# A change to a kernel

A Trainium2 kernel in raw Bass. Each change is traced through the code before it is run; then its result is given, and at the end why.

## The inputs

From the reference program:

~~~python
kernel_name = 'mk_gnn_ffn_d2_gnn_r32_93c08c'
~~~

The reference program's inputs, by name, type and shape:

~~~text
x: float32 [3125, 256]
src: int32 [50000]
dst: int32 [50000]
edge_attr_3: float32 [50000, 3]
L0_gnn_Wp1: float32 [256, 256]
L0_gnn_bp1: float32 [256]
L0_gnn_Wm1: float32 [256, 512]
L0_gnn_bm1: float32 [256]
L0_gnn_Wm2: float32 [256, 512]
L0_gnn_bm2: float32 [256]
L0_gnn_Wm3: float32 [256, 512]
L0_gnn_bm3: float32 [256]
L0_gnn_ln2_g: float32 [256]
L0_gnn_ln2_b: float32 [256]
L0_gnn_ln3_g: float32 [256]
L0_gnn_ln3_b: float32 [256]
L0_ffn_Wg: float32 [256, 8]
L0_ffn_bg: float32 [8]
L0_ffn_W1: float32 [8, 256, 1024]
L0_ffn_b1: float32 [8, 1024]
L0_ffn_W2: float32 [8, 1024, 256]
L0_ffn_b2: float32 [8, 256]
L1_gnn_W: float32 [256, 256]
L1_gnn_a_src: float32 [8, 32]
L1_gnn_a_dst: float32 [8, 32]
L1_gnn_edge_W: float32 [256, 3]
L1_gnn_edge_b: float32 [256]
L1_gnn_bias: float32 [256]
L1_ffn_gate_w: float32 [256, 16]
L1_ffn_gate_b: float32 [16]
L1_ffn_w1: float32 [16, 256, 512]
L1_ffn_w2: float32 [16, 256, 512]
L1_ffn_w3: float32 [16, 512, 256]
~~~

## The kernel

This version passes the check below. Parts that the changes do not touch are left out, as marked.

~~~python
from contextlib import ExitStack, contextmanager
import concourse.bass as bass
from concourse import mybir
ALU = mybir.AluOpType
ACT = mybir.ActivationFunctionType
AX = mybir.AxisListType
F32 = mybir.dt.float32
BF16 = mybir.dt.bfloat16
I32 = mybir.dt.int32
U32 = mybir.dt.uint32
P = 128
N = 3125
# ... lines 13 to 17 left out
D = 256
H = 8
HD = D // H
# ... lines 21 to 23 left out
TILES = 416
# ... lines 25 to 34 left out
    def __init__(self, eng, sem, at=0):
# ... lines 36 to 88 left out
    g.before = g.sb("before", [P, 1])
# ... lines 90 to 95 left out
def constants(g):
    nc = g.nc
    g.ident = g.sb("ident", [P, P])
# ... lines 99 to 104 left out
    g.ramp = g.sb("ramp", [P, P])
# ... lines 106 to 112 left out
    with nc.Block() as block:
        @block.gpsimd
        def _(pool):
            pool.memset(g.ident[:], 0.0).then_inc(zero_done, 1)
# ... lines 117 to 120 left out
            pool.affine_select(out=g.head_of[:, 0:D].rearrange("p (h d) -> p h d", h=H),
                               in_=g.head_of[:, 0:D].rearrange("p (h d) -> p h d", h=H), compare_op=ALU.not_equal, fill=1.0,
                               base=0, pattern=[[-1, H], [0, HD]], channel_multiplier=1)
            pool.affine_select(out=g.head_of[:, D:], in_=g.head_of[:, D:], compare_op=ALU.not_equal, fill=1.0,
                               base=0, pattern=[[-1, H]], channel_multiplier=1)
            pool.affine_select(out=g.ident[:], in_=g.ident[:], compare_op=ALU.not_equal, fill=1.0,
# ... lines 127 to 129 left out
            pool.iota(g.ramp[:], pattern=[[1, P]], base=0, channel_multiplier=0,
# ... lines 131 to 140 left out
        def _(dve):
            dve.wait_ge(tri_done, 2)
            dve.memset(g.onesb[:], 1.0)
            dve.tensor_copy(g.identb[:], g.ident[:])
            dve.tensor_copy(g.belowb[:], g.below[:])
            dve.wait_ge(ramp_done, 1)
            dve.tensor_scalar(g.node_base[:], g.ramp[:], float(NB), None, ALU.mult)
            dve.tensor_copy(g.rampb[:], g.ramp[:])
# ... lines 149 to 157 left out
class LayerWeights:
# ... lines 159 to 188 left out
        for at in range(0, self.PLANES, 32):
# ... lines 190 to 198 left out
    def turn_first(self, pe, ps, turned):
        for k in range(2):
            for o in range(2):
                end = pe.transpose(ps[:, k, o * P:(o + 1) * P], self.raw[self.FIRST][:, o, k * P:(k + 1) * P],
                                   self.g.ident[:])
# ... lines 204 to 209 left out
    def load_later(self, act):
# ... lines 211 to 213 left out
        for j, n in enumerate(("a_src", "a_dst")):
            for h in range(H):
                at = h * HD
                act.dma_start(self.by_head[at % P:at % P + HD, at // P, j * H + h:j * H + h + 1],
                              w["L1_gnn_" + n][h, :].unsqueeze(1), allow_slow_non_contiguous=True)\
                   .then_inc(self.vectors, 16)
        pairs = [(g.row[n][:], w[n].rearrange("(a n) -> a n", a=1)) for n in self.ROWS]
        pairs += [(g.wide[n][:], w[n].rearrange("(a n) -> a n", a=1).broadcast_to([P, D])) for n in self.SPREAD]
        for n, (matrix, bias) in self.gates.items():
            pairs += [(g.w[n][:], matrix.rearrange("(k p) e -> p k e", p=P)),
                      (g.wide[n][:], bias.rearrange("(a n) -> a n", a=1).broadcast_to([P, matrix.shape[1]]))]
        for j in range(9):
            pairs += [(g.encode_raw[3 * j:3 * j + 3, :], w["L1_gnn_edge_W"].rearrange("o f -> f o"))]
        pairs += [(g.encode_raw[27:30, :], w["L1_gnn_edge_b"].rearrange("(a n) -> a n", a=1).broadcast_to([3, D]))]
# ... lines 228 to 230 left out
    def copy_later(self, act):
        g = self.g
        for j, (n, k) in enumerate(self.blocks):
            act.wait_ge(self.turned, j + 1)
            out, turned = g.w[n][:, k, 0:D], self.ps[j % 2][:, 0:D]
            if n == "L1_gnn_W":
                out = g.w[n][:, k, 0:D + H].rearrange("p (h l) -> p h l", h=H)[:, :, 0:HD]
# ... lines 238 to 242 left out
        act.copy(g.w["L1_gnn_W"][:, :, HD:D + H:HD + 1], folded[:, :, 1, :]).then_inc(self.copied, 1)
    def turn_later(self, pe):
        pe.wait_ge(self.loaded, 16 * len(self.LATER))
        for j, (n, k) in enumerate(self.blocks):
            if j >= 2:
                pe.wait_ge(self.copied, j - 1)
            for o in range(2):
                end = pe.transpose(self.ps[j % 2][:, o * P:(o + 1) * P], self.raw[n][:, o, k * P:(k + 1) * P],
                                   self.g.ident[:])
# ... lines 252 to 260 left out
class EdgeCount:
# ... lines 262 to 282 left out
    def hot(self, dve, n):
# ... lines 284 to 287 left out
        dve.tensor_tensor(self.hot_a[:, h, :, :], self.part_b[:, cols].unsqueeze(2).broadcast_to([P, U, P]),
                          self.g.rampb[:].unsqueeze(1).broadcast_to([P, U, P]), ALU.is_equal).then_inc(self.hot_done, 1)
        dve.tensor_tensor(self.hot_b[:, h, :, :], self.col_b[:, cols].unsqueeze(2).broadcast_to([P, U, NB]),
                          self.g.rampb[:, 0:NB].unsqueeze(1).broadcast_to([P, U, NB]),
                          ALU.is_equal).then_inc(self.hot_done, 1)
# ... lines 293 to 312 left out
class NodeCount:
    U = 7
    HALVES = EC // U
    def __init__(self, g, ctx):
# ... lines 317 to 319 left out
        self.step, self.hot = sb("step", [P, 2, self.U, P], BF16), sb("hot", [P, 2, self.U, NB], BF16)
# ... lines 321 to 334 left out
    def steps(self, act, n):
# ... lines 336 to 340 left out
        for u in range(U):
            last = act.activation(self.step[:, n % 2, u, :], self.g.ramp[:], ACT.Sign,
                                  bias=self.part[:, U * n + u:U * n + u + 1], scale=1.0)
        last.then_inc(self.stepped, 1)
    def hots(self, dve, n):
# ... lines 346 to 350 left out
        dve.tensor_tensor(self.hot[:, n % 2, :, :], self.col_b[:, U * n:U * (n + 1)].unsqueeze(2).broadcast_to([P, U, NB]),
                          self.g.rampb[:, 0:NB].unsqueeze(1).broadcast_to([P, U, NB]),
                          ALU.is_equal).then_inc(self.hot_done, 1)
    def add_up(self, pe, ps):
        U, g = self.U, self.g
        for n in range(self.HALVES):
            pe.wait_ge(self.hot_done, n + 1)
            pe.wait_ge(self.stepped, n + 1)
            for u in range(U):
                end = pe.matmul(ps[:, 0:NB], self.step[:, n % 2, u, :], self.hot[:, n % 2, u, :],
# ... lines 361 to 382 left out
class Tiles:
    QUART = TILES // 4
    def __init__(self, g):
        self.g = g
        g.tile_src = g.sb("tile_src", [P, TILES], I32)
        g.tile_node = g.sb("tile_node", [P, TILES])
# ... lines 389 to 417 left out
    def windows_act(self, act):
# ... lines 419 to 424 left out
        act.dma_start(self.ends[0:self.QUART, :], self.upto[P - 1:P - 1 + P * (NB - 1):P].rearrange("(a n) -> a n", a=1)
                      .broadcast_to([self.QUART, NB - 1]), allow_slow_non_contiguous=True).then_inc(self.ends_loaded, 16)
# ... lines 427 to 431 left out
        act.dma_start(self.windows[1:EC, 5 * P:5 * P + 1], self.linear[0, P - 1:EPAD - 1:P].unsqueeze(1),
# ... lines 433 to 456 left out
    def windows_dve(self, dve):
# ... lines 458 to 460 left out
        ch.link(dve.scalar_tensor_tensor(out=self.ends[q, :], in0=self.ends[q, :], scalar=1.0, in1=g.ramp[q, 0:NB - 1],
                                         op0=ALU.add, op1=ALU.add))
        ch.link(dve.tensor_tensor(self.past[q], self.index[q, :].unsqueeze(2).broadcast_to([self.QUART, 4, NB - 1]),
                                  self.ends[q, :].unsqueeze(1).broadcast_to([self.QUART, 4, NB - 1]), ALU.is_ge))
# ... lines 465 to 467 left out
        ch.link(dve.tensor_scalar(self.node[:], g.ramp[:, 0:NB], g.first_node[:, 0:1], None, ALU.add))
# ... lines 469 to 489 left out
        self.goes_wide, self.row, self.end = sb("goes_wide", [P, 4, P]), sb("row", [P, 4]), sb("end", [P, 2, 4])
# ... lines 491 to 494 left out
    def tables_dve(self, dve):
        g, q, n = self.g, slice(0, self.QUART), self.QUART
        ch = self.ch = Chain(dve, self.chain)
        W = g.edge_window
        dst, before = W[q, :, 0:P], W[q, :, 5 * P]
        dve.wait_ge(self.q.sem, self.q.at(64))
        ch.link(dve.tensor_scalar(self.first_node[q], self.block[q], float(P), None, ALU.mult))
        ch.link(dve.tensor_tensor(self.local[q], dst, self.first_node[q].unsqueeze(2).broadcast_to([n, 4, P]), ALU.subtract))
# ... lines 503 to 512 left out
        ch.link(dve.tensor_tensor(self.comes[q], W[q, :, 0], before, ALU.is_equal))
        ch.mark(dve.tensor_tensor(self.comes[q], self.comes[q], self.within[q, :, 0], ALU.mult))
        ch.link(dve.tensor_tensor(self.one[q], self.local[q, :, 0], self.local[q, :, P - 1], ALU.is_equal))
# ... lines 516 to 522 left out
        dve.tensor_tensor(self.goes_wide[q], g.ones[q].unsqueeze(1).broadcast_to([n, 4, P]),
                          self.goes[q].unsqueeze(2).broadcast_to([n, 4, P]), ALU.mult).then_inc(self.goes_ready, 1)
# ... lines 525 to 533 left out
    def take_dve(self, dve):
# ... lines 535 to 540 left out
        dve.tensor_copy(by_tile(g.tile_node), turned()).then_inc(self.taken, 1)
        dve.wait_ge(self.turned, 3)
        dve.tensor_scalar(by_tile(g.goes_on), turned(), -1.0, BIG, ALU.add, ALU.mult).then_inc(self.taken, 1)
    def tables_pe(self, pe):
# ... lines 545 to 547 left out
        for k in range(4):
            end = pe.transpose(out(k), g.edge_window[0:n, k, P:2 * P], g.ident[0:n, 0:n])
        end.then_inc(self.turned, 1)
        pe.wait_ge(self.taken, 1)
        for k in range(4):
            end = pe.transpose(out(k), self.local[0:n, k, :], g.ident[0:n, 0:n])
# ... lines 554 to 556 left out
        for k in range(4):
            end = pe.matmul(out(k), self.goes_wide[0:n, k, :], g.ident[0:n, 0:n], start=True, stop=True)
# ... lines 559 to 570 left out
def prologue(g, src, dst, attr, x, w, weights_ctx, table):
# ... lines 572 to 586 left out
    with ExitStack() as ctx:
# ... lines 588 to 590 left out
        with ExitStack() as load_ctx:
# ... lines 592 to 598 left out
            with nc.Block() as block:
                @block.sync
                def _(sp):
                    sp.wait_ge(filled, 3)
                    load_rows(sp, dst_i, dst, 1, dst_loaded)
                    for a, b in ((0, 112), (112, P - 1)):
                        sp.dma_start(next_i[a:b, :], dst[(a + 1) * EC:b * EC + 1:EC].unsqueeze(1),
                                     allow_slow_non_contiguous=True).then_inc(dst_loaded, 16)
                        sp.dma_start(before_i[a + 1:b + 1, :], dst[(a + 1) * EC - 1:b * EC:EC].unsqueeze(1),
# ... lines 608 to 678 left out
def place_edges(g, ctx):
# ... lines 680 to 709 left out
    with nc.Block() as block:
        @block.tensor
        def _(pe):
            unsorted = pe.value_load(g.unsorted[0:1, 0:1], min_val=0, max_val=1)
            with pe.If(unsorted > 0):
                counting.add_up(pe, ps_count)
                pe.wait_ge(start_ready, 1)
                pe.matmul(ps_seen[:, 0:NB], g.ident[:], start[:], start=True, stop=True).then_inc(seen_ready, 1)
                def step(c, k, last=False):
                    hot, hot_col = hot_a[:, k, :], hot_b[:, k, :]
                    pe.wait_ge(turned_copied, c + 1)
                    pe.transpose(ps_hotT[:, k % 2, 0:P], hot, g.identb[:]).then_inc(turned, 1)
# ... lines 722 to 731 left out
                    pe.matmul(ps_seen[:, 0:NB], hot, hot_col, start=False, stop=True,
# ... lines 733 to 756 left out
        def _(dve):
            unsorted = dve.value_load(g.unsorted[0:1, 0:1], min_val=0, max_val=1)
            with dve.If(unsorted > 0):
                counting.split(dve)
                for n in range(counting.HALVES):
                    counting.hot(dve, n)
# ... lines 763 to 768 left out
                with dve.Fori(0, ROUNDS) as i:
                    dve.wait_ge(seen_ready, U * i + 1)
                    dve.tensor_tensor(hot_a[:], part_base[:, ds(U * i, U)].unsqueeze(2).broadcast_to([P, U, P]),
                                      g.node_base[:].unsqueeze(1).broadcast_to([P, U, P]), ALU.is_equal).then_inc(hot_ready, 1)
                    dve.tensor_tensor(hot_b[:], col[:, ds(U * i, U)].unsqueeze(2).broadcast_to([P, U, NB]),
                                      g.ramp[:, 0:NB].unsqueeze(1).broadcast_to([P, U, NB]), ALU.is_equal)\
# ... lines 775 to 815 left out
def first_layer(g, x_loaded, first_loaded, table):
# ... lines 817 to 828 left out
    with ExitStack() as ctx:
# ... lines 830 to 838 left out
        with nc.Block() as block:
            @block.vector
            def _(dve):
# ... lines 842 to 871 left out
                ch.mark(dve.tensor_tensor(keep[:, 1:EC], dst[:, 1:EC], dst[:, 0:EC - 1], ALU.is_equal))
                ch.link(dve.tensor_tensor(goes_on[:], dst[:, EC - 1:EC], g.before[:], ALU.is_equal))
                ch.mark(dve.tensor_scalar(g.keep_neg[:], keep[:], -1.0, BIG, ALU.add, ALU.mult))
                ch.mark(dve.tensor_scalar(goes_on_row[:], g.ones[:], goes_on[:, 0:1], None, ALU.mult))
                ch.mark(dve.tensor_scalar(in_first[:], dst, dst[:, 0:1], None, ALU.is_equal))
                ch.link(dve.tensor_tensor(g.carry_in_neg[:], dst[:, 0:1], g.before[:], ALU.is_equal))
# ... lines 878 to 909 left out
            def _(pe):
                pe.wait_ge(first_loaded, 64)
                weights.turn_first(pe, ps_w, weights_turned)
                def turn(b):
# ... lines 914 to 916 left out
                    for j in range(2):
                        end = pe.transpose(ps_t[:, b % BANKS, j * P:(j + 1) * P], g.cur[:, b, j * P:(j + 1) * P], g.ident[:])
# ... lines 919 to 935 left out
                pe.matmul(ps_w[:, 0, 0:P], goes_on_row[:], g.ident[:], start=True, stop=True).then_inc(cont_turned, 1)
# ... lines 937 to 1016 left out
def pool_layer(g, name, table, states, x, weights, bias, product, residual, out, next_table=None, moments=False, first=False, windows=False, tables=False):
# ... lines 1018 to 1043 left out
    with ExitStack() as ctx:
# ... lines 1045 to 1061 left out
        with nc.Block() as block:
# ... lines 1063 to 1191 left out
            def _(pe):
                def turn(b):
                    if b >= 2:
                        pe.wait_ge(x_copied, b - 1)
                    for j in range(2):
                        end = pe.transpose(ps_x[:, b % 2, j * P:(j + 1) * P], x[:, b, j * P:(j + 1) * P], g.ident[:])
# ... lines 1198 to 1218 left out
                for j in range(2):
                    end = pe.transpose(ps_t[:, j * P:(j + 1) * P], state[:, (EC - 1) % U, j * P:(j + 1) * P], g.ident[:])
                end.then_inc(turned, 1)
                pe.wait_ge(carried, 1)
                for j in range(2):
                    end = pe.transpose(ps_c[:, j * P:(j + 1) * P], runs[:, j, 0:P], g.ident[:])
                end.then_inc(turned, 1)
                def turn_best(b):
# ... lines 1227 to 1229 left out
                    for j in range(2):
                        end = pe.transpose(ps_x[:, b % BANKS, j * P:(j + 1) * P], best[:, b % R, j * P:(j + 1) * P], g.ident[:])
# ... lines 1232 to 1268 left out
def dense(g, name, x, weights, width, out, table=None, relu_bias=None, x_table=None):
# ... lines 1270 to 1274 left out
    with ExitStack() as ctx:
# ... lines 1276 to 1278 left out
        with nc.Block() as block:
            @block.tensor
            def _(pe):
                def turn(b):
                    if b >= BANKS:
                        pe.wait_ge(copied, b - BANKS + 1)
                    for j in range(2):
                        last = pe.transpose(ps_t[:, b % BANKS, j * P:(j + 1) * P], x[:, b, j * P:(j + 1) * P], g.ident[:])
# ... lines 1287 to 1334 left out
def attention(g, name, table, states, x, bias):
    nc = g.nc
    B, PAIRS, QUADS = 8, 4, 2
    BATCHES = TILES // B
    W, A, L = D + 2 * H, D + H, HD + 1
    QUART, SLOTS = TILES // 4, 3 * B
# ... lines 1341 to 1348 left out
    scan_chain, argued, raised, tops_cut, back_turned, parts_in = (sem("scan_chain"), sem("argued"), sem("raised"),
                                                                   sem("tops_cut"), sem("back_turned"), sem("parts_in"))
    weighed, hot_built, summed, evicted = sem("weighed"), sem("hot_built"), sem("summed"), sem("evicted")
    states_stored = [sem(f"states_stored{k}") for k in range(2)]
    to_dve, to_pe, to_act, to_pool, tail, used_rows = (sem("to_dve"), sem("to_pe"), sem("to_act"), sem("to_pool"),
                                                       sem("tail"), sem("used_rows"))
    ends_turned, joined, share_chain, argued_chain = sem("ends_turned"), sem("joined"), sem("share_chain"), sem("argued_chain")
    got = g.dma_counts[0:6]
    ends_got, firsts_got, firsts_stored = g.dma_counts[6], g.dma_counts[7], g.dma_counts[8]
    last_got = g.dma_counts[0:2 * R]
    quads = TILES // 4
    at_quad = lambda k: (got[k % 6], 64 * (k // 6 + 1))
    for k in range(6):
        got[k].made = 64 * len(range(k, quads, 6))
    ends_got.made, firsts_got.made, firsts_stored.made = 64, 64, 64
    states_v = states.rearrange("(t j) f -> j t f", j=P)
    slots = lambda first, n: slice(first % SLOTS, first % SLOTS + n)
    with ExitStack() as ctx:
        sb = lambda n, s, d=F32: g.sb(name + "_" + n, s, d, ctx)
        rows = sb("rows", [P, NB, A])
        at_src = sb("at_src", [P, SLOTS, W])
        spread = sb("spread", [P, 2, B * P])
        nodes = sb("nodes", [P, 2, B * P], BF16)
        stack = sb("stack", [30, 2, B * P], BF16)
        flags = sb("flags", [B * H, 2, 2, P + 1])
        score = sb("score", [P, 2, B, H])
        flat = lambda tile: tile[:].rearrange("p b f -> p (b f)")
        cur, new, spare = flat(g.cur), flat(g.new), g.edge_flat[:]
        state = cur[:, 0:2 * B * W].rearrange("p (s t f) -> p s t f", s=2, t=B)
        hot = cur[:, 2 * B * W:2 * B * W + 4 * 4 * P].rearrange("p (s t j) -> p s t j", s=4, t=4)
        part = new[:, 0:4 * PARTS * W].rearrange("p (s t f) -> p s t f", s=PARTS, t=4)
        prod = sb("prod", [P, 4, A])
        renc = spare[:, 0:4 * A].rearrange("p (s t f) -> p s t f", s=2, t=2)
        runs64 = spare[0:B * H, 4 * A:4 * A + P]
        arg64 = spare[0:B * H, 4 * A + P:4 * A + 2 * P]
        tops64 = spare[0:B * H, 4 * A + 2 * P:4 * A + 3 * P]
        back64 = spare[0:B * H, 4 * A + 3 * P:4 * A + 5 * P].rearrange("p (a e) -> p a e", a=2)
        by_head = lambda ap: ap.rearrange("p t (h l) -> p t h l", h=H)
        by_8 = at_src[0:H, B:SLOTS, :].rearrange("p t f -> p (t f)")
        top_8, top_runs = by_8[:, 0:TILES], by_8[:, TILES:2 * TILES + 1]
        args8 = by_8[:, 2 * TILES + 1:4 * TILES + 1].rearrange("p (a t) -> p a t", a=2)
        faded = by_8[:, 4 * TILES + 1:6 * TILES + 1].rearrange("p (a t) -> p a t", a=2)
        ends_t = cur[:, 0:3 * TILES].rearrange("p (j t) -> p j t", j=3)
        sum_runs = cur[:, 3 * TILES:6 * TILES + 3].rearrange("p (j t) -> p j t", j=3)
        carry = new[0:QUART, 0:4 * A].rearrange("p (c f) -> p c f", c=4)
        share = new[:, 4 * A:4 * A + R * D].rearrange("p (r f) -> p r f", r=R)
        small = new[:, 4 * A + R * D:4 * A + R * D + 8 * 4 * H]
        join = small[:, 0:4 * 4 * H].rearrange("p (z a c h) -> p z a c h", z=2, a=2, c=4)
        carry_top = small[:, 4 * 4 * H:5 * 4 * H].rearrange("p (c h) -> p c h", c=4)
        both_top = small[:, 5 * 4 * H:6 * 4 * H].rearrange("p (c h) -> p c h", c=4)
        per_head = small[:, 6 * 4 * H:6 * 4 * H + R * H].rearrange("p (r h) -> p r h", r=R)
        ps_e = g.ps(name + "_e", [P, 512], ctx=ctx)
# ... lines 1401 to 1406 stand in the diff
                table_v = table.rearrange("(q j) f -> j q f", j=P)
                for q in range(0, NB, R):
                    sp.dma_start(rows[:, q:q + R, :], table_v[:, q:q + R, 0:A]).then_inc(rows_loaded, 16)
                sp.wait_ge(ready, 3)
                def load(i):
                    k = i % 2
                    cols = slice(B * P * i, B * P * (i + 1))
                    if i >= 2:
                        sp.wait_ge(spread_built, i - 1)
                    sp.dma_start(nodes[:, k, :], g.tile_nodes[cols].rearrange("(a n) -> a n", a=1).broadcast_to([P, B * P]))\
                      .then_inc(nodes_in[k], 16)
                    if i >= 2:
                        sp.wait_ge(encoded, PAIRS * (i - 1))
                    for j in range(3):
                        sp.dma_start(stack[9 * j:9 * j + 9, k, :], g.tile_attr[:, cols]).then_inc(stack_in[k], 16)
                    if i >= 2:
                        sp.wait_ge(tops_cut, i - 1)
                    sp.dma_start(flags[:, k, :, 0:P], g.tile_flags[B * i:B * (i + 1)].rearrange("t h a e -> (t h) a e"))\
                      .then_inc(flags_in[k], 16)
                def store(i):
                    sp.wait_ge(evicted, B * (i + 1))
                    sp.dma_start(states_v[:, B * i:B * (i + 1), :], state[:, i % 2, :, :]).then_inc(states_stored[i % 2], 16)
                for i in range(BATCHES + 4):
                    if i < BATCHES:
                        load(i)
                    if i >= 4:
                        store(i - 4)
                for k in range(2):
                    sp.wait_ge(states_stored[k], 16 * len(range(k, BATCHES, 2)))
            @block.gpsimd
            def _(pool):
                for t in range(TILES):
                    if t >= SLOTS and t % 4 == 0:
                        pool.wait_ge(weighed, (t - SLOTS) // 4 + 1)
                    pool.indirect_dma_start(
                        out=at_src[:, t % SLOTS, :], out_offset=None, in_=table,
                        in_offset=bass.IndirectOffsetOnAxis(ap=g.tile_src[:, t:t + 1], axis=0))\
                        .then_inc(at_quad(t // 4)[0].sem, 16)
                pool.wait_ge(weighed, quads)
                for k in range(2):
                    pool.wait_ge(states_stored[k], 16 * len(range(k, BATCHES, 2)))
                for index, to, q in ((g.row_last, 0, ends_got), (g.row_first, 4, firsts_got)):
                    for k in range(4):
                        pool.indirect_dma_start(
                            out=at_src[0:QUART, to + k, :], out_offset=None, in_=states,
                            in_offset=bass.IndirectOffsetOnAxis(ap=index[0:QUART, k:k + 1], axis=0)).then_inc(q.sem, 16)
                pool.wait_ge(to_pool, 1)
                for k in range(4):
                    pool.indirect_dma_start(
                        out=states, in_=at_src[0:QUART, 4 + k, :], in_offset=None,
                        out_offset=bass.IndirectOffsetOnAxis(ap=g.row_first[0:QUART, k:k + 1], axis=0)).then_inc(firsts_stored.sem, 16)
                pool.wait_ge(firsts_stored.sem, firsts_stored.at(64))
                for b in range(NB):
                    i, k = b // R, b % R
                    if i >= 2 and k == 0:
                        pool.wait_ge(used_rows, i - 1)
                    pool.indirect_dma_start(
                        out=at_src[:, 8 + R * (i % 2) + k, :], out_offset=None, in_=states,
                        in_offset=bass.IndirectOffsetOnAxis(ap=g.sum_row[:, b:b + 1], axis=0))\
                        .then_inc(last_got[b % (2 * R)].sem, 16)
            @block.tensor
            def _(pe):
                def front(p, blocks):
                    i, j = p // PAIRS, p % PAIRS
                    if j == 0:
                        pe.wait_ge(stack_in[i % 2], 48 * (i // 2 + 1))
                        pe.wait_ge(spread_built, i + 1)
                    if p >= 1:
                        pe.wait_ge(enc_taken, p)
                    for t in range(2):
                        at = P * (2 * j + t)
                        end = pe.matmul(ps_e[:, t * D:(t + 1) * D], stack[:, i % 2, at:at + P], g.encode[:], start=True, stop=True)
                    end.then_inc(encoded, 1)
                    if p >= 2:
                        pe.wait_ge(prod_done, p - 1)
                    for t in range(2):
                        at = P * (2 * j + t)
                        end = pe.matmul(ps_h[:, 2 * (p % 2) + t, 0:A], spread[:, i % 2, at:at + P],
                                        rows[:, ds(blocks[2 * j + t], 1), :].rearrange("p a f -> p (a f)"), start=True, stop=True)
                    end.then_inc(expanded, 1)
                def turn_scores(i):
                    pe.wait_ge(scored, i + 1)
                    if i >= 1:
                        pe.wait_ge(parts_in, QUADS * i)
                    pe.transpose(ps_b[0:B * H, 0:P], score[:, i % 2, :, :].rearrange("p t h -> p (t h)"), g.ident[:])\
                      .then_inc(scores_turned, 1)
# ... lines 1493 to 1500 stand in the diff
                        pe.wait_ge(weighed, k + 1)
                        pe.wait_ge(hot_built, k + 1)
                    for t in range(4 * k + 2 * half, 4 * k + 2 * half + 2):
                        if t >= 2:
                            pe.wait_ge(evicted, t - 1)
                        pe.matmul(ps_sum[:, t % 2, 0:W], hot[:, k % 4, t % 4, :], part[:, k % PARTS, t % 4, :],
                                  start=True, stop=True).then_inc(summed, 1)
                pe.wait_ge(rows_loaded, 16 * (NB // R))
                for s in range(BATCHES + 3):
                    if s < BATCHES:
                        _, blocks = nc.values_load_multi_w_load_instructions(
                            g.tile_block[0:1, B * s:B * (s + 1)], engines=[mybir.EngineType.PE], min_val=0, max_val=NB - 1,
                            skip_runtime_bounds_check_because="a count of 24 comparisons")
                    if s < BATCHES:
                        front(PAIRS * s, blocks)
                        front(PAIRS * s + 1, blocks)
                    if 1 <= s <= BATCHES:
                        turn_scores(s - 1)
                    if s >= 3:
                        sums(QUADS * (s - 3), 0)
                        sums(QUADS * (s - 3), 1)
                    if s < BATCHES:
                        front(PAIRS * s + 2, blocks)
                    if 1 <= s <= BATCHES:
                        turn_back(s - 1)
                    if s >= 3:
                        sums(QUADS * (s - 3) + 1, 0)
                    if s < BATCHES:
                        front(PAIRS * s + 3, blocks)
                    if s >= 3:
                        sums(QUADS * (s - 3) + 1, 1)
                pe.wait_ge(ends_got.sem, ends_got.at(64))
                pe.wait_ge(parts_in, QUADS * BATCHES)
                n = QUART
                cut = [(0, P), (P, P), (2 * P, H)]
                for k in range(4):
                    end = pe.transpose(ps_b[0:H, n * k:n * (k + 1)], at_src[0:n, k, A:W], g.ident[0:n, 0:n])
                end.then_inc(to_dve, 1)
                for j, (at, m) in enumerate(cut):
                    for k in range(4):
                        end = pe.transpose(ps_h[0:m, j, n * k:n * (k + 1)], at_src[0:n, k, at:at + m], g.ident[0:n, 0:n])
                end.then_inc(ends_turned, 1)
                pe.wait_ge(to_pe, 2)
                pe.wait_ge(evicted, TILES)
                for a, place in ((0, (ps_sum[:, 0, :], ps_sum[:, 1, :], ps_e)), (1, (ps_h[:, 0, :], ps_h[:, 1, :], ps_h[:, 2, :]))):
                    for j, (at, m) in enumerate(cut):
                        end = pe.matmul(place[j][0:m, 0:TILES], g.head_of[:, at:at + m], faded[:, a, :], start=True, stop=True)
                    end.then_inc(to_dve, 1)
                pe.wait_ge(to_pe, 4)
                for k in range(4):
                    end = pe.transpose(ps_b[0:n, H * k:H * (k + 1)], top_runs[:, k:TILES:4], g.ident[0:H, 0:H])
                end.then_inc(to_dve, 1)
                for k in range(4):
                    for j, (at, m) in enumerate(cut):
                        end = pe.transpose(ps_h[0:n, k, at:at + m], sum_runs[0:m, j, k:TILES:4], g.ident[0:m, 0:m])
                end.then_inc(to_dve, 1)
            @block.scalar
            def _(act):
                act.preload_act_table(ACT.Exp)
                act.wait_ge(ready, 2)
                def positive(p):
                    act.wait_ge(encoded, p + 1)
                    if p >= 2:
                        act.wait_ge(prod_done, p - 1)
                    act.activation(by_head(renc[:, p % 2, :, :])[:, :, :, 0:HD],
                                   ps_e[:].rearrange("p (t h l) -> p t h l", t=2, h=H), ACT.Relu).then_inc(enc_taken, 1)
                def raise_scores(i):
                    act.wait_ge(argued, i + 1)
                    if i >= 1:
                        act.wait_ge(back_turned, i)
                    act.activation(back64[:, 0, :], arg64, ACT.Exp).then_inc(raised, 1)
                def send_parts(i):
                    act.wait_ge(back_turned, i + 1)
# ... lines 1574 to 1582 stand in the diff
                        i = t // B
                        if i >= 2 and t % B == 0:
                            act.wait_ge(states_stored[i % 2], 16 * (i // 2))
                        act.copy(state[:, i % 2, t % B, :], ps_sum[:, t % 2, 0:W]).then_inc(evicted, 1)
                for s in range(BATCHES + 3):
                    if s < BATCHES:
                        positive(PAIRS * s)
                        positive(PAIRS * s + 1)
                    if s >= 3:
                        evict(QUADS * (s - 3), 0)
                    if 1 <= s <= BATCHES:
                        raise_scores(s - 1)
                    if s >= 3:
                        evict(QUADS * (s - 3), 1)
                    if s < BATCHES:
                        positive(PAIRS * s + 2)
                    if s >= 3:
                        evict(QUADS * (s - 3) + 1, 0)
                    if s < BATCHES:
                        positive(PAIRS * s + 3)
                    if 1 <= s <= BATCHES:
                        send_parts(s - 1)
                    if s >= 3:
                        evict(QUADS * (s - 3) + 1, 1)
                act.wait_ge(ends_turned, 1)
                for k in range(2):
                    act.wait_ge(states_stored[k], 16 * len(range(k, BATCHES, 2)))
                by_tile = lambda ap: ap.rearrange("p (c t) -> p t c", c=4)
                for j, m in ((0, P), (1, P), (2, H)):
                    act.copy(ends_t[0:m, j, :].rearrange("p (t c) -> p t c", c=4), by_tile(ps_h[0:m, j, 0:TILES])).then_inc(tail, 1)
                act.wait_ge(tail, 3)
                act.sem_inc(to_pe, 1)
                act.wait_ge(to_act, 1)
                act.activation(faded[:], args8[:], ACT.Exp).then_inc(to_pe, 1)
                act.wait_ge(to_act, 2)
                act.activation(join[0:QUART, 1, :, :, :], join[0:QUART, 0, :, :, :], ACT.Exp).then_inc(joined, 1)
            @block.vector
            def _(dve):
                dve.memset(renc[:].rearrange("p s t (h l) -> p (s t h) l", h=H)[:, :, HD:L], 1.0).then_inc(ready, 1)
                dve.memset(stack[:], 1.0).then_inc(ready, 1)
                dve.memset(flags[:, :, :, P:P + 1], -BIG).then_inc(ready, 1)
                dve.tensor_tensor(x[:], x[:], bias.unsqueeze(1).broadcast_to([P, NB, D]), ALU.add).then_inc(ready, 1)
                dve.wait_ge(ready, 4)
                def build_spread(i):
                    dve.wait_ge(nodes_in[i % 2], 16 * (i // 2 + 1))
                    if i >= 2:
                        dve.wait_ge(expanded, PAIRS * (i - 1))
                    dve.tensor_scalar(spread[:, i % 2, :], nodes[:, i % 2, :], g.part_index[:, 0:1], None, ALU.is_equal)\
                       .then_inc(spread_built, 1)
                def product(p):
                    dve.wait_ge(expanded, p + 1)
                    dve.wait_ge(enc_taken, p + 1)
                    j = 2 * (p % 2)
                    if j == 0 and p >= 2:
                        dve.wait_ge(reduced, p // 2)
                    dve.tensor_tensor(prod[:, j:j + 2, :], ps_h[:, j:j + 2, 0:A], renc[:, p % 2, :, :], ALU.mult).then_inc(prod_done, 1)
                def reduce_quad(k):
                    dve.wait_ge(prod_done, 2 * (k + 1))
                    dve.tensor_reduce(score[:, k // 2 % 2, 4 * (k % 2):4 * (k % 2) + 4, :],
                                      by_head(prod[:]), AX.X, ALU.add).then_inc(reduced, 1)
                def finish_scores(i):
                    dve.wait_ge(reduced, QUADS * (i + 1))
                    for k in range(QUADS * i, QUADS * (i + 1)):
                        q, upto = at_quad(k)
                        dve.wait_ge(q.sem, q.at(upto))
                    s = score[:, i % 2, :, :]
                    ch = Chain(dve, scan_chain, 2 * i)
                    if i >= 1:
                        ch.sync()
                    ch.mark(dve.tensor_tensor(s, s, at_src[:, slots(B * i, B), A:W], ALU.add))
                    dve.wait_ge(scan_chain, 2 * i + 1)
                    dve.scalar_tensor_tensor(out=s, in0=s, scalar=0.2, in1=s, op0=ALU.mult, op1=ALU.max).then_inc(scored, 1)
                def scan_up(i):
                    dve.wait_ge(scores_turned, i + 1)
                    dve.wait_ge(flags_in[i % 2], 16 * (i // 2 + 1))
                    dve.tensor_tensor_scan(runs64, flags[:, i % 2, 0, 0:P], ps_b[0:B * H, 0:P], 0.0, ALU.add, ALU.max)\
                       .then_inc(scan_chain, 1)
                def scan_down(i):
                    dve.wait_ge(scan_chain, 2 * i + 2)
                    dve.tensor_tensor_scan(tops64[:, ::-1], flags[:, i % 2, 0, P:0:-1], runs64[:, ::-1], 0.0, ALU.add, ALU.max)\
                       .then_inc(argued_chain, 1)
                def argue(i):
                    dve.wait_ge(argued_chain, i + 1)
                    if i >= 1:
                        dve.wait_ge(raised, i)
                    dve.tensor_tensor(arg64, ps_b[0:B * H, 0:P], tops64, ALU.subtract).then_inc(argued, 1)
                def cut_tops(i):
                    if i >= 1:
                        dve.wait_ge(back_turned, i)
                    dve.tensor_tensor(back64[:, 1, :], tops64, flags[:, i % 2, 1, 0:P], ALU.mult).then_inc(tops_cut, 1)
                def weigh(k):
                    dve.wait_ge(parts_in, k + 1)
# ... lines 1675 to 1686 stand in the diff
                    if last:
                        finish_scores(s - 1)
                    if new:
                        product(PAIRS * s)
                    if last:
                        scan_up(s - 1)
                        scan_down(s - 1)
                    if old:
                        build_hot(QUADS * (s - 2))
                    if last:
                        argue(s - 1)
                    if new:
                        product(PAIRS * s + 1)
                        reduce_quad(QUADS * s)
                    if last:
                        cut_tops(s - 1)
                    if s + 1 < BATCHES:
                        build_spread(s + 1)
                    if old:
                        weigh(QUADS * (s - 2))
                    if new:
                        product(PAIRS * s + 2)
                    if old:
                        build_hot(QUADS * (s - 2) + 1)
                        weigh(QUADS * (s - 2) + 1)
                    if new:
                        product(PAIRS * s + 3)
                        reduce_quad(QUADS * s + 1)
                n = QUART
                ch = Chain(dve, share_chain)
                by_tile = lambda ap: ap.rearrange("p (c t) -> p t c", c=4)
                in_tiles = lambda ap: ap.rearrange("p (t c) -> p t c", c=4)
                dve.wait_ge(to_dve, 1)
                dve.wait_ge(evicted, TILES)
                for k in range(2):
                    dve.wait_ge(states_stored[k], 16 * len(range(k, BATCHES, 2)))
                ch.mark(dve.memset(top_runs[:, 0:1], -BIG))
                ch.mark(dve.memset(sum_runs[:, :, 0:1], 0.0))
                ch.link(dve.tensor_copy(in_tiles(top_8), by_tile(ps_b[0:H, 0:TILES])))
                ch.link(dve.tensor_tensor_scan(top_runs[:, 1:TILES + 1], g.goes_on[0:H, :], top_8, -BIG, ALU.add, ALU.max))
                ch.mark(dve.tensor_tensor(args8[:, 0, :], top_8, top_runs[:, 1:TILES + 1], ALU.subtract))
                ch.link(dve.tensor_tensor(args8[:, 1, :], top_runs[:, 0:TILES], g.goes_on[0:H, :], ALU.add))
                ch.link(dve.tensor_tensor(args8[:, 1, :], args8[:, 1, :], top_runs[:, 1:TILES + 1], ALU.subtract))
                dve.sem_inc(to_act, 1)
                dve.wait_ge(to_dve, 2)
                dve.wait_ge(tail, 3)
                for j, (m, fade) in enumerate(((P, ps_sum[:, 0, :]), (P, ps_sum[:, 1, :]), (H, ps_e))):
# ... lines 1734 to 1744 left out
                ch.link(dve.tensor_tensor(carry_top[0:n], ps_b[0:n, 0:4 * H].rearrange("p (c h) -> p c h", c=4),
                                          g.comes_in[0:n].unsqueeze(2).broadcast_to([n, 4, H]), ALU.add))
                ch.link(dve.tensor_tensor(both_top[0:n], carry_top[0:n], first[:, :, A:W], ALU.max))
                ch.mark(dve.tensor_tensor(join[0:n, 0, 0, :, :], first[:, :, A:W], both_top[0:n], ALU.subtract))
# ... lines 1749 to 1752 left out
                wide = lambda a: join[0:n, 1, a, :, :].unsqueeze(3).broadcast_to([n, 4, H, HD])
                heads = lambda ap: ap.rearrange("p c (h l) -> p c h l", h=H)
                ch.mark(dve.tensor_copy(first[:, :, A:W], both_top[0:n]))
                ch.mark(dve.tensor_tensor(heads(first[:, :, 0:D]), heads(first[:, :, 0:D]), wide(0), ALU.mult))
                ch.mark(dve.tensor_tensor(first[:, :, D:A], first[:, :, D:A], join[0:n, 1, 0, :, :], ALU.mult))
                ch.mark(dve.tensor_tensor(heads(carry[:, :, 0:D]), heads(ps_h[0:n, :, 0:D]), wide(1), ALU.mult))
                ch.link(dve.tensor_tensor(carry[:, :, D:A], ps_h[0:n, :, D:A], join[0:n, 1, 1, :, :], ALU.mult))
                ch.link(dve.tensor_tensor(first[:, :, 0:A], first[:, :, 0:A], carry[:], ALU.add))
# ... lines 1761 to 1763 left out
                for i in range(NB // R):
# ... lines 1765 to 1768 left out
                    ch.link(dve.tensor_scalar(per_head, row[:, i % 2, :, D:A], 1e-10, None, ALU.max))
                    ch.link(dve.reciprocal(per_head, per_head))
                    ch.link(dve.tensor_tensor(per_head, per_head, g.has_edge[:, cols].unsqueeze(2)
                                              .broadcast_to([P, R, H]), ALU.mult))
                    ch.link(dve.tensor_tensor(heads_of(share), heads_of(row[:, i % 2, :, 0:D]),
                                              per_head.unsqueeze(3).broadcast_to([P, R, H, HD]), ALU.mult))
# ... lines 1775 to 1787 left out
        self.nothing = None
# ... lines 1789 to 1792 left out
def route(g, m, logits, biases):
# ... lines 1794 to 1800 left out
    S = m.STREAMS
# ... lines 1802 to 1809 left out
    with ExitStack() as ctx:
        sb = lambda k, s, d=F32: g.sb(n + "_" + k, s, d, ctx)
        best, which = sb("best", [P, NB, 8]), sb("which", [P, NB, 8], U32)
        chosen, hot, upto = sb("chosen", [P, NB, 2]), sb("hot", [P, C, X]), sb("upto", [P, C, X])
# ... lines 1814 to 1829 left out
        with nc.Block() as block:
            @block.vector
            def _(dve):
                ch = Chain(dve, own)
                ch.mark(dve.tensor_scalar(no_node[:], g.part_index[:], N // NB - 0.5, -1000.0, ALU.is_gt, ALU.mult))
                ch.link(dve.tensor_tensor(logits[:], logits[:], g.wide[n][:].unsqueeze(1).broadcast_to([P, NB, X]), ALU.add))
# ... lines 1836 to 1844 left out
                ch.link(dve.tensor_tensor(hot[:], chosen[:].rearrange("p b j -> p (b j)").unsqueeze(2).broadcast_to([P, C, X]),
                                          g.ramp[:, 0:X].unsqueeze(1).broadcast_to([P, C, X]), ALU.is_equal))
                for e in range(X):
                    ch.mark(dve.tensor_tensor_scan(upto[:, :, e], g.ones[:, 0:C], hot[:, :, e], 0.0, ALU.mult, ALU.add))
# ... lines 1849 to 1864 left out
                ch.link(dve.tensor_tensor(upto[:], upto[:], base[:].unsqueeze(1).broadcast_to([P, C, X]), ALU.add))
                ch.link(dve.tensor_tensor(upto[:], upto[:], hot[:], ALU.mult))
# ... lines 1867 to 1872 left out
                ch.link(dve.tensor_tensor(hot_tile[:], tile_of[:].unsqueeze(2).broadcast_to([P, C, m.tiles]),
                                          order[:].unsqueeze(1).broadcast_to([P, C, m.tiles]), ALU.is_equal))
                ch.mark(dve.tensor_scalar(node_parts[:, :, 0, :], hot_tile[:], g.part_index[:, 0:1], None, ALU.mult))
                ch.mark(dve.tensor_tensor(node_parts[:, :, 1, :], hot_tile[:],
                                          g.ramp[:, 0:C].unsqueeze(2).broadcast_to([P, C, m.tiles]), ALU.mult))
                ch.mark(dve.tensor_copy(node_parts[:, :, 2, :], hot_tile[:]))
                ch.link(dve.tensor_tensor(hot_in[:], in_tile[:].unsqueeze(2).broadcast_to([P, C, P]),
                                          g.ramp[:].unsqueeze(1).broadcast_to([P, C, P]), ALU.is_equal))
                dve.sem_inc(placed_ready, 1)
                ch.link(dve.tensor_tensor(passed[:], order[:].unsqueeze(2).broadcast_to([P, m.tiles, X]),
                                          tiles_upto[:].unsqueeze(1).broadcast_to([P, m.tiles, X]), ALU.is_ge))
# ... lines 1884 to 1886 left out
                ch.link(dve.tensor_tensor(repeat[:, S:], tile_f[:, S:], tile_f[:, 0:m.tiles - S], ALU.is_equal))
# ... lines 1888 to 1892 left out
                ch.mark(dve.tensor_scalar(spare[:], g.ramp[:, 0:T], float(P), float(P * C), ALU.mult, ALU.add))
# ... lines 1894 to 1922 left out
            if biases:
                @block.sync
                def _(sp):
                    sp.dma_start(raw_b1[:], biases[0]).then_inc(biases_loaded, 16)
                    sp.dma_start(m.b2[:], biases[1].unsqueeze(0).broadcast_to([P, X, D])).then_inc(biases_loaded, 16)
                    sp.wait_ge(biases_loaded, 32)
            @block.tensor
            def _(pe):
                if biases:
                    pe.wait_ge(biases_loaded, 32)
                    for j in range(HC):
                        last = pe.transpose(ps_b1[:, j * X:(j + 1) * X], raw_b1[:, j * P:(j + 1) * P], g.ident[0:X, 0:X])
# ... lines 1935 to 1944 left out
def experts(g, m, weights_in, weights_out, x, final):
# ... lines 1946 to 1949 left out
    T, S = m.tiles, m.STREAMS
# ... lines 1951 to 1965 left out
    back = (g.cur, g.new)
    stored = g.out_counts
    with ExitStack() as ctx:
# ... lines 1969 to 1974 left out
        nothing = sb("nothing", [1, S, NI + 1])
# ... lines 1976 to 1978 left out
        with nc.Block() as block:
# ... lines 1980 to 2022 left out
            def _(pe):
# ... lines 2024 to 2027 left out
                def turn(i, k):
# ... lines 2029 to 2032 left out
                    for j in range(2):
                        last = pe.transpose(ps_t[:, s, j * P:(j + 1) * P], row[:, s, j * P:(j + 1) * P], g.ident[:])
# ... lines 2035 to 2075 left out
            def _(act):
# ... lines 2077 to 2108 left out
                for i in range(NB // R):
                    cols = slice(R * i, R * (i + 1))
                    for j in range(2):
                        for a, b in ((0, wide), (wide, top)):
                            act.dma_start(back[j][a:b, cols, :], rows_v[a:b, j, cols, :]).then_inc(back_loaded[i], 16)
            @block.vector
            def _(dve):
# ... lines 2116 to 2147 left out
                for t in range(NB + 4):
                    for b, j, added in ((t, 0, first), (t - 1, 1, second)):
# ... lines 2150 to 2155 left out
                        dve.scalar_tensor_tensor(out=x[0:top, b, :], in0=back[j][0:top, b, :],
# ... lines 2157 to 2188 left out
        m.nothing = weights_out[0, 0:1, 0:1]
# ... lines 2190 to 2193 left out
def write_program(nc, A, out):
    with ExitStack() as ctx:
# ... lines 2196 to 2200 left out
        with ExitStack() as weights_ctx:
            prologue(g, A["src"], A["dst"], A["edge_attr_3"], A["x"], A, weights_ctx, table)
# ... lines 2203 to 2209 left out
        mixture(g, mix0, g.x, (A["L0_ffn_b1"], A["L0_ffn_b2"]),
                [A["L0_ffn_W1"]], A["L0_ffn_W2"])
        W = D + 2 * H
# ... lines 2213 to 2218 left out
        mixture(g, mix1, g.x, None, [A["L1_ffn_w1"], A["L1_ffn_w2"]], A["L1_ffn_w3"], out)
# ... lines 2220 to 2234 left out
~~~

## The check

Each version is built for the chip and then run in the instruction-level simulator with its race detector on. The run must end, and the outputs must be finite and agree with the reference within bounds. A version can fail by a data race, a semaphore race, a deadlock, NaN or inf, wrong values, a read of memory that it has not written, or a refusal by the build. The simulator fills memory that was never written with NaN and refuses most reads of bytes that still belong to an earlier tile. The race detector takes semaphore waits and drains, with what follows from them, as order. Queue order serves between TensorE's matmuls and transposes, except in the row-tile case below; on another engine it does not order a compute instruction's write after an earlier compute instruction's read, whatever the distance. It also counts as data races, when nothing orders them, two engines on one PSUM bank and 32-partition quadrant, reads included; two matmuls from different row tiles of one tiling mode into one bank and quadrant; and two Pool instructions in which different Q7 cores both read or both write the same 16 partitions, the cores being counted from each operand's start partition. A wait on an engine's compute instruction covers its earlier compute instructions. Most reads of SBUF or PSUM bytes last written under another tensor's name are refused, padding included.

## Change 1, to the kernel above

~~~diff
--- before.py
+++ after.py
@@ -1401,6 +1401,7 @@
         ps_h = g.ps(name + "_h", [P, 4, 512], ctx=ctx)
         ps_sum = g.ps(name + "_sum", [P, 2, 512], ctx=ctx)
         ps_b = g.ps(name + "_b", [P, 512], ctx=ctx)
+        back_of = lambda i: ps_b[:, P * (1 + i % 2):P * (2 + i % 2)].rearrange("p (a t h) -> p a t h", a=2, t=B)
         with nc.Block() as block:
             @block.sync
             def _(sp):
@@ -1493,8 +1494,11 @@
                 def turn_back(i):
                     pe.wait_ge(raised, i + 1)
                     pe.wait_ge(tops_cut, i + 1)
+                    if i >= 2:
+                        pe.wait_ge(weighed, QUADS * (i - 1))
                     for a in range(2):
-                        end = pe.transpose(ps_b[:, P + B * H * a:P + B * H * (a + 1)], back64[:, a, :], g.ident[0:B * H, 0:B * H])
+                        at = P * (1 + i % 2) + B * H * a
+                        end = pe.transpose(ps_b[:, at:at + B * H], back64[:, a, :], g.ident[0:B * H, 0:B * H])
                     end.then_inc(back_turned, 1)
                 def sums(k, half):
                     if half == 0:
@@ -1574,9 +1578,8 @@
                     for k in range(QUADS * i, QUADS * (i + 1)):
                         if k >= PARTS:
                             act.wait_ge(summed, 4 * (k - PARTS + 1))
-                        both = ps_b[:, P:2 * P].rearrange("p (a t h) -> p a t h", a=2, t=B)
                         act.copy(part[:, k % PARTS, :, D:W].rearrange("p t (a h) -> p a t h", a=2),
-                                 both[:, :, 4 * (k % 2):4 * (k % 2) + 4, :]).then_inc(parts_in, 1)
+                                 back_of(i)[:, :, 4 * (k % 2):4 * (k % 2) + 4, :]).then_inc(parts_in, 1)
                 def evict(k, half):
                     for t in range(4 * k + 2 * half, 4 * k + 2 * half + 2):
                         act.wait_ge(summed, t + 1)
@@ -1675,12 +1678,15 @@
                     p = part[:, k % PARTS, :, :]
                     dve.tensor_tensor(p[:, :, 0:D].rearrange("p t (h l) -> p t h l", h=H),
                                       by_head(at_src[:, slots(4 * k, 4), 0:A])[:, :, :, 0:HD],
-                                      p[:, :, D:A].unsqueeze(3).broadcast_to([P, 4, H, HD]), ALU.mult).then_inc(weighed, 1)
+                                      back_of(k // QUADS)[:, 0, 4 * (k % 2):4 * (k % 2) + 4, :].unsqueeze(3)
+                                      .broadcast_to([P, 4, H, HD]), ALU.mult).then_inc(weighed, 1)
                 def build_hot(k):
                     if k >= 4:
                         dve.wait_ge(summed, 4 * (k - 3))
-                    dve.tensor_tensor(hot[:, k % 4, :, :], g.tile_node[:, 4 * k:4 * k + 4].unsqueeze(2).broadcast_to([P, 4, P]),
-                                      g.ramp[:].unsqueeze(1).broadcast_to([P, 4, P]), ALU.is_equal).then_inc(hot_built, 1)
+                    dve.scalar_tensor_tensor(out=hot[:, k % 4, :, :], in0=g.ramp[:].unsqueeze(1).broadcast_to([P, 4, P]),
+                                             scalar=0.0,
+                                             in1=g.tile_node[:, 4 * k:4 * k + 4].unsqueeze(2).broadcast_to([P, 4, P]),
+                                             op0=ALU.add, op1=ALU.is_equal).then_inc(hot_built, 1)
                 build_spread(0)
                 for s in range(BATCHES + 2):
                     new, last, old = s < BATCHES, 1 <= s <= BATCHES, s >= 2
~~~

### Trace

1. The diff, hunk by hunk.
   - Hunk 1 adds `back_of(i)`: a view of `ps_b` columns 128..255 for even i and 256..383 for odd i, shaped [P, 2, 8, 8].
   - Hunk 2 makes `turn_back(i)` write the half chosen by i % 2, with a new wait `weighed >= QUADS * (i - 1)` for i >= 2.
   - Hunk 3 makes `send_parts` on ACT read `back_of(i)`.
   - Hunk 4 makes `weigh(k)` on DVE read its weights from `back_of(k // QUADS)` in PSUM instead of from `part[:, ..., D:A]` in SBUF. `build_hot(k)` becomes a `scalar_tensor_tensor`.

2. Shapes of the new view. `ps_b` is [P, 512] fp32, which is 2048 bytes per partition, one bank. For i = 1 the columns are 256..383, within 512. B * H = 64, so a = 0 writes at..at+63 and a = 1 writes at+64..at+127. The view splits 128 as a=2, t=8, h=8, so `[:, 0, 0:4, :]` is [P, 4, 8]. `.unsqueeze(3).broadcast_to([P, 4, H, HD])` matches in0 [P, 4, 8, 32]. The shapes are right.

3. Are the weights the same values? Previously `part[..., D:W]` was a copy of `both[:, :, 4*(k%2)...]` with a on the outer of (a h), so D:A held a = 0. The new operand is a = 0 with the same t range. For k = 5, k // QUADS = 2, half 0, t 4..7 of batch 2. The values match. The operand is fp32 and only this one input is in PSUM, so the Trainium skill's limit of one PSUM tensor input on VectorE holds.

4. `build_hot`: (ramp + 0.0) is_equal tile_node. The sides of the comparison are swapped, and equality is symmetric. Adding 0.0 keeps small integers. in0 is broadcast over t and in1 over j, both [P, 4, P], and the output `hot[:, k % 4, :, :]` is [P, 4, P] inside `cur`. All operands start at partition 0 in SBUF. Both the semaphore `hot_built` and the `summed` wait are kept.

5. Can the new wait deadlock? `turn_back(i)` runs in PE round s = i + 1 and wants 2 * (i - 1) weighings. For i = 2 it wants 2, which are weigh(0) and weigh(1), made in DVE round 2. DVE round 3 must reach `cut_tops(2)` first in any case, which comes after round 2. For i = 51 the wait is 100, made by round 51, before round 52's `cut_tops(51)`. No cycle comes from it.

6. Is a half overwritten too early? `turn_back(2)` writes half 0 after weighed >= 2, so batch 0's reads are over. ACT's reads of batch 0 are over too, since `turn_scores(1)` already waited for parts_in >= 2. By bytes, the double buffering is sound.

7. Bytes are not the only measure, since both halves lie in one bank with the scores. `turn_back` transposes [64, 128] into [128, 64], so the PE writes all four quadrants of the `ps_b` bank. `weigh` reads all 128 partitions of the same bank. The question is what orders DVE weigh(batch i-1) against PE `turn_back(i)`.

   DVE round s = 2 runs:
   - finish_scores(1), product(8), scan_up(1), scan_down(1), build_hot(0);
   - argue(1), product(9), reduce_quad(4), cut_tops(1), build_spread(3);
   - weigh(0), product(10), build_hot(1), weigh(1), product(11), reduce_quad(5).

   PE round s = 2 runs front(8), front(9), turn_scores(1), front(10), turn_back(1), front(11).

   `turn_back(1)` waits for raised >= 2, which is ACT's Exp after argue(1), and for tops_cut >= 2, which is cut_tops(1). Both of those DVE instructions precede weigh(0). For i = 1 the guard `if i >= 2` adds nothing.

   Before it, front(10) waits enc_taken >= 10 and prod_done >= 9, thus up to product(8), which is again before weigh(0). So nothing on the PE side waits for weigh(0).

8. The other direction: does weigh(0) wait for `turn_back(1)`? It waits `parts_in >= 1`, given by send_parts(0) in ACT round 1, after back_turned >= 1 only. cut_tops(1) waits back_turned >= 1, which is `turn_back(0)`. `back_turned >= 2` is wanted on DVE first by cut_tops(2) in round 3. Nothing orders weigh(0) after `turn_back(1)`. The two are unordered and both touch the `ps_b` bank, one as a PE write and one as a DVE read.

9. A middle trip, s = 10: `turn_back(9)` waits weighed >= 16, covering weigh(0)..weigh(15). DVE round 10 runs weigh(16) and weigh(17) after cut_tops(9). sums(14, ...) earlier in this PE round wants weighed >= 15. So weigh(16) is again unordered with `turn_back(9)`, on every round to s = 52.

10. A second pair: ACT `send_parts(1)` reads the bank after back_turned >= 2, while DVE weigh(0) or weigh(1) may be reading it. ACT's wait on `summed` is guarded by k >= PARTS, and it reaches back to quads whose weighing is older. The value of PARTS is not printed, so for later k its exact reach is open. Reads against reads count as a bank conflict too. The Trainium skill's PSUM page says the same of colliding engines in one bank and quadrant, disjoint columns included.

11. `turn_scores` against `weigh`: `turn_scores(s-1)` waits `scored >= s`, made in DVE round s after the previous round's weighings, and scan_up(s-1) waits for it before this round's weigh. That pair is ordered. At the tail, the `ps_b` transposes follow sums(103, 0), whose wait weighed >= 104 covers the last weigh. That is closed as well.

12. Weighing: shapes, values, legality and progress hold. The fault is that `weigh` moved its reads into a bank that the PE rewrites in the same round, and the new wait covers only the batch two back, as if halves of a bank were separate. The pair weigh(0) / `turn_back(1)` has no ordering path on any schedule and is met in round 2. The forecast is a data race reported as a PSUM bank conflict on `ps_b`.

Verdict before the run: it fails with a data race (chance of passing: 3 in 100).

### Result

The version failed with a data race.

~~~text
PsumBankConflict: PSUM bank conflict (core 0): PE WRITE(ps_att_b) and the earlier DVE READ(ps_att_b) both use PSUM bank 7, partitions 0-31, and nothing orders them: the earlier instruction is DVE instruction #2290 and engine PE is only synchronized with DVE instructions through #2285.
Prior Instruction I-26420 : DVE TensorTensor wait:S[att_parts_in]>=2 out=[dt.float32@sb_new_set+1088:[[6400, 128], [272, 4], [1, 256]]] in=[dt.float32@sb_att_at_src_set+1088:[[6528, 128], [272, 4], [33, 8], [1, 32]], dt.float32@ps_att_b_set+160:[[512, 128], [1, 32], [0, 32]]] op=AluOpType.mult  update:S[att_weighed]++1
Current Instruction I-18429 :  PE Matmult wait:S[att_tops_cut]>=2 out=[dt.float32@ps_att_b_set+256:[[512, 128], [1, 64]]] in=[dt.float32@sb_ident_set:[[128, 64], [1, 64]], dt.float32@sb_edge_rows_set+1440:[[2568, 64], [1, 128]]] start_tensor_calc=True stop_tensor_calc=True is_transpose=True tile_size=(64, 128) tile_position=(0, 0) 
~~~

## Trying a fix

Steps 7 and 8 found this: the DVE read at `ps_b` column 160 is `weigh(1)`, the PE write at 256 is `turn_back(1)`. Step 10's conflict also occurs within one batch: `weigh(2 * i)` awaits only the first of `send_parts(i)`'s two copies. Both waits must cover whole batches.

~~~diff
--- before.py
+++ after.py
@@ -1495,6 +1495,6 @@
                     pe.wait_ge(raised, i + 1)
                     pe.wait_ge(tops_cut, i + 1)
-                    if i >= 2:
-                        pe.wait_ge(weighed, QUADS * (i - 1))
+                    if i >= 1:
+                        pe.wait_ge(weighed, QUADS * i)
                     for a in range(2):
                         at = P * (1 + i % 2) + B * H * a
@@ -1675,5 +1675,5 @@
                     dve.tensor_tensor(back64[:, 1, :], tops64, flags[:, i % 2, 1, 0:P], ALU.mult).then_inc(tops_cut, 1)
                 def weigh(k):
-                    dve.wait_ge(parts_in, k + 1)
+                    dve.wait_ge(parts_in, QUADS * (k // QUADS + 1))
                     p = part[:, k % PARTS, :, :]
                     dve.tensor_tensor(p[:, :, 0:D].rearrange("p t (h l) -> p t h l", h=H),
~~~

`turn_back(i)` now follows batch i - 1's weighings, so `send_parts(i)` does too, and weighing batch i follows both of its copies. The risk is deadlock: in round s, `weigh(2 * s - 3)` needs `product(4 * s + 2)` first, whose `front` precedes `turn_back(s - 1)` on PE, and its `positive` needs only earlier `sums`. The unprinted PARTS leaves a small doubt about `send_parts`; no cycle shows for likely values. Chance of passing: 90 in 100.

The patched version passed the check.

The pass confirms both waits together and no deadlock with the real `PARTS`, whose value is not printed; not run on a chip. It cures the fault but gives up overlapping `turn_back(i)` with weighing batch i - 1, so the two halves no longer buy overlap.

"`weigh(2 * i)` awaits only the first" clashes only at `weigh(102)`: earlier, `scan_up` covers both copies. "needs only earlier `sums`" omits `raise_scores`, `prod_done` and the `states_stored` wait in `evict`; none of them waits for `turn_back(s - 1)`.

## Why change 1 failed

Between two engines, order is needed per PSUM bank and quadrant, disjoint columns included: the check counts such accesses as a race when nothing orders them, and the Trainium skill's PSUM page describes the same hazard. Before the change, `weigh` read its weights from `part` in SBUF and stayed off the bank.

A chip is exposed too: that page measures overlapping PE writes and VectorE reads as `PSUM_COLLISION`, mostly with wrong read data (this kernel not run on a chip).

The trace in hindsight. Steps 7 and 8 decided it, and they hold. The trace centred on `weigh(0)`; the message names `weigh(1)`, which step 7 lists later in the same unprotected stretch.

Step 10's second pair, `send_parts(1)` against `weigh(0)` or `weigh(1)`, is not named by the message. The patched version orders it, since `send_parts(1)` follows `turn_back(1)`, which now waits `weighed` >= 2.

The trace missed a third pair, in the last batch: `weigh(102)` waited `parts_in` >= 103 while the second copy of `send_parts(51)` could still read the bank. In earlier batches `scan_up` of the same DVE round follows a `turn_scores` that waits for both copies, but round 53 has neither. The raised `parts_in` wait removes the pair; no run names it.

To carry over. When an operand moves from an SBUF copy to PSUM, check every other engine's access to that bank and quadrant against the new read. Double buffering by columns inside one bank and quadrant does not separate two engines there, so a wait that protects only the reused columns is not enough by itself.
